# A change to a kernel

A Trainium2 kernel in raw Bass. Each change is traced through the code before it is run; then its result is given, and at the end why.

## The inputs

From the reference program:

~~~python
kernel_name = 'mk_conv_attn_hybrid_d2_conv_nhwc128_r4_942bb1'
~~~

The reference program's inputs, by name, type and shape:

~~~text
x: float32 [16, 56, 56, 32]
L0_conv_norm1_g: float32 [32]
L0_conv_norm1_b: float32 [32]
L0_conv_qkv_w: float32 [96, 32]
L0_conv_qkv_b: float32 [96]
L0_conv_out_w: float32 [32, 32]
L0_conv_out_b: float32 [32]
L0_conv_pe_table: float32 [4, 169]
L0_conv_norm2_g: float32 [32]
L0_conv_norm2_b: float32 [32]
L0_conv_mlp_w1: float32 [128, 32]
L0_conv_mlp_b1: float32 [128]
L0_conv_mlp_w2: float32 [32, 128]
L0_conv_mlp_b2: float32 [32]
L1_attn_Wq: float32 [32, 32]
L1_attn_bq: float32 [32]
L1_attn_Wk: float32 [32, 32]
L1_attn_bk: float32 [32]
L1_attn_Wv: float32 [32, 32]
L1_attn_bv: float32 [32]
L1_ffn_gate_w: float32 [16, 32]
L1_ffn_gate_b: float32 [16]
L1_ffn_weight1: float32 [16, 33, 128]
L1_ffn_weight2: float32 [16, 129, 32]
~~~

## The kernel

This version passes the check below. Parts that the changes do not touch are left out, as marked.

~~~python
from contextlib import ExitStack
import numpy as np
import concourse.bass as bass
from concourse import mybir
F32 = mybir.dt.float32
F16 = mybir.dt.float16
ALU = mybir.AluOpType
ACT = mybir.ActivationFunctionType
AX_X = mybir.AxisListType.X
B, H, W, C = 16, 56, 56, 32
S = H * W
WS, SHIFT, NH = 7, 3, 4
HD = C // NH
HIDDEN = 4 * C
L = WS * WS
GB = 4
G = B // GB
NC = H // WS
CT = WS * W
NU = W // WS // 2
HALO = H + SHIFT
SP = W // 2
PI = S // SP
T = 128
NT = -(-S // T)
TL = S - (NT - 1) * T
KN = 448
NK = S // KN
QC = 4 * T
NQ = -(-S // QC)
E, TOP, EH = 16, 8, 128
DEPTH = 4
LAG = 2
PB = 8
NEG = -3.0e38
VS_REP, VS_FOLD, VS_BV = 1, 5, 6
VS_GN = VS_BV + 2 + 2 * G
VS_STAGE0 = VS_GN + 2
CONST = {}
# ... lines 40 to 44 left out
NCONST = _at
# ... lines 46 to 48 left out
    def put(name, value):
        at, w = CONST[name]
        c[:, at:at + w] = value
# ... lines 52 to 72 left out
def conv_attention_moe(nc, a, cst_d, out):
    ctx = ExitStack()
    with ctx:
        ctx.enter_context(nc.allow_non_contiguous_dma("small weights, token rows"))
        def sb(name, shape, dt=F32):
            return ctx.enter_context(nc.sbuf_tensor(name, shape, dt))
        def sem(name):
            return ctx.enter_context(nc.semaphore(name))
        xa_d = nc.dram_tensor("xa_scratch", (B * C, S), F32, kind="Internal").ap()
        res_d = nc.dram_tensor("res_scratch", (B * C, S), F32, kind="Internal").ap()
# ... lines 83 to 111 left out
        ARENA = 21600
        arena = sb("arena", [128, ARENA])
        at = [0]
        def carve(n, parts=128):
            v = arena[0:parts, at[0]:at[0] + n]
            at[0] += n
            assert at[0] <= ARENA
            return v
# ... lines 120 to 139 left out
        xa = carve(CT)
        rt = carve(CT)
        at[0] = 0
        xr = carve(S, 96)
        q2 = [carve(S // 2).bitcast(F16) for _ in range(2)]
        k2 = [carve(S // 2).bitcast(F16) for _ in range(2)]
        hi = carve(KN).bitcast(F16).rearrange("p (i n) -> p i n", i=2)
        pk = carve(DEPTH * 2 * QC).rearrange("p (i n) -> p i n", i=DEPTH)
        vf = [carve(NT * C).rearrange("p (t n) -> p t n", t=NT) for _ in range(2)]
        ua = carve(QC)
        res = [carve(NT * C).rearrange("p (t c) -> p t c", t=NT) for _ in range(2)]
        mxp = carve(4 * 8).rearrange("p (t n) -> p t n", t=4)
        mq = carve(8)
        rden = carve(8)
        oa = carve(2 * 4 * C).rearrange("p (i t c) -> p i t c", i=2, t=4)
        lnc = carve(NT * C).rearrange("p (t c) -> p t c", t=NT)
        lnq = carve(NT * C).rearrange("p (t c) -> p t c", t=NT)
        lnv = carve(5 * NT).rearrange("p (i t) -> p i t", i=5)
# ... lines 158 to 173 left out
        ps = ctx.enter_context(nc.psum_tensor("ps", [128, 8, 512], F32))
        def cv(name, parts=128, at_=0):
            o, w = CONST[name]
            return cst[at_:at_ + parts, o:o + w]
# ... lines 178 to 197 left out
        att = {n: sem("attn_" + n) for n in (
            "load", "prod", "hi", "vprod", "vcopy", "score1", "mxp", "maxall", "mrow", "mcopy", "score2", "exp",
            "av", "acopy", "out", "rden", "o", "tok", "ln", "ss", "xf", "ring")}
# ... lines 201 to 204 left out
        VB_, PT_, XB, YB, ZB = 2, 3, 5, 6, 7
        x_d = a["x"].rearrange("b h w c -> b (h w) c")
        out_d = out.rearrange("b h w c -> b (h w) c")
        def col(v):
            return v.rearrange("(n o) -> n o", o=1)
        def image(g, row, rows):
            return ximg[:, bass.ds(g * HALO + row, rows), :]
        def tile_rows(t):
            return T if t < NT - 1 else TL
        def chunk_tiles(c):
            return range(4 * c, min(4 * c + 4, NT))
        def chunk_cols(c):
            return min(QC, S - QC * c)
        steps2 = []
        for c in range(NQ - 1):
            for t in range(0, NT - 1, 2):
                steps2.append((c, [(t, 0), (t + 1, QC)], [(T, 0, 2, QC)]))
            steps2.append((c, [(NT - 1, 0)], [(TL, 0, 1, QC)]))
        per = QC // TL
        steps2.append((NQ - 1, [(t, TL * t) for t in range(2 * per)], [(T, 0, 2, QC)]))
        steps2.append((NQ - 1, [(t, TL * (t - 2 * per)) for t in range(2 * per, NT)], [(T, 0, 1, QC), (TL, 1, 1, TL)]))
        NSTEP = len(steps2)
        assert NT == 3 * per + 1 and NSTEP % DEPTH == 0
        first_of = [[x[0] for x in steps2].index(c) for c in range(NQ)]
        last_of = [first_of[c + 1] - 1 for c in range(NQ - 1)] + [NSTEP - 1]
        def sums_at(x):
            y = x - LAG
            k = (y + (NSTEP if y < 0 else 0)) - first_of[steps2[y][0]]
            if k == NT // 2:
                return [y]
            return [y - 1, y] if k % 2 else []
        summed_at = [x + LAG for x in last_of]
        out_at = [x + LAG + 1 for x in last_of]
        over_at = [x + LAG + 2 for x in last_of]
        def chunks_at(when, x):
            return [(c, 0) for c in range(NQ) if when[c] == x] + [(c, 1) for c in range(NQ) if when[c] == x + NSTEP]
        NV = -(-NT // 7)
        FP = NK * NT
        lead = [("proj", n) for n in range(2 * NK)] + [("value", n) for n in range(NV)] + \
               [("max", k) for k in range(NK * 4)]
        jobs = [("max", k) for k in range(NK * 4, FP)] + lead
        NJ = len(jobs)
        def jobs_until(x):
            return min(NJ, NJ * (x + 1) // (NSTEP - 3))
        def jobs_at(x, last):
            part = range(jobs_until(x - 1) if x else 0, jobs_until(x))
            return [(j, *jobs[j]) for j in part if not (last and j >= FP - 28)]
        turn_at = {}
        for c in range(1, NQ):
            need = min(NK * 4 * (c + 1), FP) - 28
            turn_at[min(x for x in range(NSTEP) if jobs_until(x) >= need) + 1] = c
        turn_at[min(x for x in range(NSTEP) if jobs_until(x) >= NJ) + 1] = NQ
        assert all(x <= (first_of + [NSTEP])[c] - 1 for x, c in turn_at.items()) and len(turn_at) == NQ
        LN_AT = 8
        NX = -(-NT // 4)
        weights = 5 + 2 + 9 * GB + 1 + 12 + 2 + PB
        @block.sync
        def _(sp):
            sp.dma_start(cst[:, :], cst_d).then_inc(s_cst, 16)
            count = [0]
            def load(dst, src):
                sp.dma_start(dst, src).then_inc(s_w, 16)
                count[0] += 1
            def load_input(g):
                if g:
                    sp.wait_ge(s_xorder, g)
                sp.dma_start(xin.rearrange("p b n c -> p b (n c)"), x_d[GB * g:GB * (g + 1)].rearrange("b (p n) c -> p b (n c)", p=PI))\
                  .then_inc(s_xin, 16)
# ... lines 273 to 313 left out
            def load_image(b):
                if isinstance(b, int):
                    xa_i, res_i = xa_b[b], res_b[b]
                else:
                    xa_i, res_i = (v[bass.ds(b, 1)].rearrange("o p n -> (o p) n") for v in (xa_b, res_b))
                sp.dma_start(xr[0:C, :], xa_i).then_inc(att["load"], 16)
                sp.dma_start(xr[2 * C:3 * C, :], res_i).then_inc(att["load"], 16)
# ... lines 321 to 337 left out
        def _(pool):
# ... lines 339 to 347 left out
            def subtract(v, u):
                i = u % 2
                pool.wait_ge(conv["max"], v + 1)
                s3 = sc[0:113, i, :].rearrange("p (m k) -> p m k", k=L)
                pool.tensor_tensor(s3, s3, mx[0:113, i, :].rearrange("p (m o) -> p m o", o=1)
                                   .broadcast_to([113, GB * NH, L]), ALU.subtract).then_inc(conv["sub"], 1)
            def probabilities(v, u):
                i = u % 2
                pool.wait_ge(conv["rsum"], v + 1)
                pool.tensor_tensor(pr[0:113, i, :].rearrange("p (m k) -> p m k", k=64)[:, :, 0:L],
                                   ex[0:113, i, :].rearrange("p (m k) -> p m k", k=L),
                                   mx[0:113, 2 + i, :].rearrange("p (m o) -> p m o", o=1)
                                   .broadcast_to([113, GB * NH, L]), ALU.mult).then_inc(conv["prob"], 1)
            def residual(n):
                pool.wait_ge(ln[2]["norm"], n + 1)
                if not (isinstance(n, int) and n == 0):
                    pool.wait_ge(conv["stored"], n * 32)
                pool.tensor_tensor(rt[:, :], t1[:, :], xa[:, :], ALU.add).then_inc(conv["rt"], 1)
            def chunk(it, post=True, pre=True):
                for u in range(NU):
                    v = it * NU + u
                    if u + 1 < NU or pre:
                        probabilities(v + 1, u + 1)
                    if u == 0 and post:
                        residual(it - 2)
                    if u + 2 < NU or pre:
                        subtract(v + 2, u + 2)
# ... lines 375 to 386 left out
            def slot(b):
                return 0 if isinstance(b, int) and b == B - 1 else b + 1
            def tokens(b, p, c):
                k, rows = len(chunk_tiles(c)), tile_rows(4 * c)
                i = (NQ * p + c) % 2
                pool.wait_ge(att["o"], b * NQ + c + 1)
                pool.tensor_tensor(tok[0:rows, bass.ds(slot(b), 1), 4 * c:4 * c + k, :].rearrange("p o t c -> p (o t) c"),
                                   oa[0:rows, i, 0:k, :], res[p][0:rows, 4 * c:4 * c + k, :], ALU.add)\
                    .then_inc(att["tok"], 1)
            def normalize_slot(b):
                k = 0 if isinstance(b, int) and b == B else b
                pool.wait_ge(att["ln"], b * 5 + 5)
                pool.tensor_tensor(lnv[:, 4, :], lnv[:, 3, :], half[:, :], ALU.pow).then_inc(s_pow, 1)
                pool.wait_ge(s_pow, b + 1)
                pool.tensor_tensor(xf[:, :, bass.ds(k, 1), :].rearrange("p t o c -> p (t o) c"), lnc[:, :, :],
                                   lnv[:, 4, :].rearrange("p (t o) -> p t o", o=1).broadcast_to([128, NT, C]),
                                   ALU.mult).then_inc(att["xf"], 1)
            def image_steps(b, p, first=False):
                for x in range(NSTEP):
                    for c, late in chunks_at(out_at, x):
                        if not (late and first):
                            tokens(b - late, (p + late) % 2, c)
                    if x == LN_AT + 12:
                        normalize_slot(b)
# ... lines 411 to 421 left out
        def _(act):
# ... lines 423 to 431 left out
            for g in range(G):
                act.wait_ge(s_xin, 16 * (g + 1))
                if g >= 2:
                    act.wait_ge(s_xt, NK * (g - 1))
                act.activation(xin2[:, g % 2], xin.rearrange("p b n c -> p n b c"), ACT.Copy).then_inc(s_xorder, 1)
            act.wait_ge(s_vec, VS_GN)
            act.activation(gn[:, :, 2], gn[:, :, 1], ACT.Sqrt, bias=cv("eps")[:, 0:1]).then_inc(s_gsd, 1)
            def square(n, k, bank, bias=None):
                act.wait_ge(ln[k]["center"], n + 1)
                if bias is None:
                    act.activation(sq[:, :], ps[:, bank, 0:CT], ACT.Square).then_inc(ln[k]["square"], 1)
                else:
                    act.activation(sq[:, :], ps[:, bank, 0:CT], ACT.Square, bias=bias).then_inc(ln[k]["square"], 1)
            def root(n, k):
                act.wait_ge(ln[k]["var"], n + 1)
                act.activation(sd[:, k, :], ps[:, ZB, 0:CT], ACT.Sqrt, bias=cv("eps")[:, 0:1]).then_inc(ln[k]["std"], 1)
            def exponentials(v, u):
                act.wait_ge(conv["sub"], v + 1)
                act.activation(ex[0:113, u % 2, :], sc[0:113, u % 2, :], ACT.Exp).then_inc(conv["exp"], 1)
            def probs_a(v, u):
                act.wait_ge(conv["ptrans"], 2 * v + 1)
                act.activation(pt[:, u % 2, 0:4 * 113].rearrange("p (n q) -> p n q", q=113),
                               ps[:, PT_, :].rearrange("p (n q) -> p n q", q=128)[:, :, 0:113], ACT.Copy)\
                   .then_inc(conv["pcopy_a"], 1)
            def weighted_copy(v, u):
                act.wait_ge(conv["av"], v + 1)
                at_ = 4 * C * 2 + 2 * L * (u % 2)
                act.activation(oc[:, :].rearrange("p (r w c) -> p w r c", r=WS, c=WS)[:, 2 * u:2 * u + 2],
                               ps[:, VB_, at_:at_ + 2 * L].rearrange("p (w r c) -> p w r c", r=WS, c=WS), ACT.Copy)\
                   .then_inc(conv["oc"], 1)
            def queries(n):
                act.wait_ge(conv["qz"], n * 2 + 1)
                for j in range(GB):
                    act.activation(qz[:, j, :], ps[:, YB, 0:CT], ACT.Identity, bias=bv[:, BQM + j:BQM + j + 1],
                                   scale=bv[:, SQM + j:SQM + j + 1])
            def keys(n):
                act.wait_ge(conv["qz"], n * 2 + 2)
                for h in range(NH):
                    last = act.activation(kz[:, h, :], ps[:, ZB, 0:CT], ACT.Identity, bias=bv[:, BKH + h:BKH + h + 1],
                                          scale=cv("head4")[:, h:h + 1])
                last.then_inc(conv["kz"], 1)
            def gelu(n, j):
                act.wait_ge(conv["hid"], n * GB + j + 1)
                act.activation(gh[:, j, :], ps[:, (XB, XB, XB, YB)[j], 0:CT], ACT.Gelu, bias=bv[:, B1:B1 + 1])\
                   .then_inc(conv["gelu"], 1)
# ... lines 477 to 527 left out
            root(G * NC - 1, 1)
            for j in range(GB):
                gelu(G * NC - 1, j)
            square(G * NC - 1, 2, YB)
            root(G * NC - 1, 2)
            def split_or_copy(b, kind, n, j):
                bank = 4 + j % 2
                if kind == "proj":
                    act.wait_ge(att["prod"], b * (2 * NK) + n + 1)
                    act.activation(hi[0:96, n % 2, :], ps[0:96, bank, 0:KN], ACT.Copy).then_inc(att["hi"], 1)
                elif kind == "value":
                    p = par(b)
                    act.wait_ge(att["vprod"], b * NV + n + 1)
                    k = min(7, NT - 7 * n)
                    if n == NV - 1:
                        k -= 1
                        act.activation(vf[p][0:TL, NT - 1, :], ps[0:TL, bank, 2 * C * k:2 * C * k + C], ACT.Copy)
                    src = ps[:, bank, 0:2 * C * k].rearrange("p (t n) -> p t n", n=2 * C)
                    act.activation(vf[p][:, 7 * n:7 * n + k, :], src[:, :, 0:C], ACT.Copy).then_inc(att["vcopy"], 1)
            def max_row(b, p, c):
                n = chunk_cols(c)
                act.wait_ge(att["mrow"], b * NQ + c + 1)
                act.activation(q2[p][96:97, QC * c:QC * c + n], ps[96:97, 7, 0:n], ACT.Copy).then_inc(att["mcopy"], 1)
            def sums_copy(b, c):
                n = chunk_cols(c)
                act.wait_ge(att["av"], b * NSTEP + last_of[c] + 1)
                act.activation(ua[:, 0:n], ps[:, 6, 0:n], ACT.Copy).then_inc(att["acopy"], 1)
            def image_steps(b, p, first=False, last=False):
                par_of[0] = p
                for x in range(NSTEP):
                    act.wait_ge(att["score2"], b * NSTEP + x + 1)
                    if x >= DEPTH or not first:
                        act.wait_ge(att["av"], b * NSTEP + x - DEPTH + 1)
                    for rows, bank, k, n in steps2[x][2]:
                        e = act.activation(
                            pk[0:rows, x % DEPTH, QC * bank:QC * (bank + k)].rearrange("p (k n) -> p k n", k=k)[:, :, 0:n],
                            ps[0:rows, 2 * (x % 2) + bank:2 * (x % 2) + bank + k, 0:n], ACT.Exp, scale=float(C) ** -0.5)
                    e.then_inc(att["exp"], 1)
                    for j, kind, n in jobs_at(x, last):
                        if kind != "max":
                            split_or_copy(b + 1, kind, n, j + NJ * p)
                    if x in turn_at and not (last and turn_at[x] == NQ):
                        if turn_at[x] == NQ:
                            max_row(b + 1, 1 - p, 0)
                        else:
                            max_row(b, p, turn_at[x])
                    for c, late in chunks_at(summed_at, x):
                        if not (late and first):
                            sums_copy(b - late, c)
            par_of = [1]
            def par(b):
                return 1 - par_of[0]
# ... lines 580 to 591 left out
            for h in range(B // PB):
                for gg in range(2):
# ... lines 594 to 597 left out
                    for n in range(NK):
                        act.wait_ge(moe["logit"], NK * (2 * h + gg) + n + 1)
                        act.activation(lg[64 * gg:64 * gg + 64, KN * n:KN * n + KN], ps[64 * gg:64 * gg + 64, 7, 0:KN],
                                       ACT.Identity, bias=gateb[64 * gg:64 * gg + 64, 0:1]).then_inc(moe["logitc"], 1)
                act.wait_ge(moe["top"], 2 * h + 2)
                act.activation(pe_[:, :], lg[:, :], ACT.Exp, bias=st[:, 0:1], accum_out=st[:, 1:2]).then_inc(moe["exp"], 1)
                for n in range(1, NX, 2):
                    act.wait_ge(moe["mt"], NX * h + n + 1)
# ... lines 606 to 611 left out
        def _(dve):
            steps = [0]
            def step(ins, wait=True):
                steps[0] += 1
                ins.then_inc(s_vec, 1)
                if wait:
                    dve.wait_ge(s_vec, steps[0])
            def bcast(v, n):
                return v.rearrange("p (o c) -> p o c", o=1).broadcast_to([v.shape[0], n, v.shape[1]])
# ... lines 621 to 633 left out
            def mask(name, n):
                return cv(name).rearrange("p (j o) -> p j o", o=1).broadcast_to([128, GB, n])
# ... lines 636 to 687 left out
            def place(n):
                return n // NC, n % NC
            def group_norm(n):
                g, c = place(n)
                mean = gn[:, bass.ds(g, 1), 0]
                rstd = gn[:, bass.ds(g, 1), 3]
                xg3 = xg[:, :].rearrange("p (r c) -> p r c", c=W)
                src = image(g, c * WS, WS)
                dve.tensor_scalar(xg3[:, :, SHIFT:W], src[:, :, 0:W - SHIFT], mean, rstd, ALU.subtract, ALU.mult)
                dve.tensor_scalar(xg3[:, :, 0:SHIFT], src[:, :, W - SHIFT:W], mean, rstd, ALU.subtract, ALU.mult)\
                   .then_inc(conv["xg"], 1)
            def bias_and_max(v, u):
                i = u % 2
                dve.wait_ge(conv["score"], v + 1)
                dve.tensor_tensor(sc[0:113, i, :].rearrange("p (b j n) -> p b j n", b=2, j=2),
                                  ps[0:113, 0:2, 0:2 * NH * L].rearrange("p b (j n) -> p b j n", j=2),
                                  relb[0:113, :, :].rearrange("p (b j h) k -> p b j (h k)", b=1, j=1)
                                  .broadcast_to([113, 2, 2, NH * L]), ALU.add).then_inc(conv["bias"], 1)
                dve.wait_ge(conv["bias"], v + 1)
                dve.tensor_reduce(mx[0:113, i, :], sc[0:113, i, :].rearrange("p (m k) -> p m k", k=L), AX_X, ALU.max)\
                   .then_inc(conv["max"], 1)
            def sums(v, u):
                i = u % 2
                dve.wait_ge(conv["exp"], v + 1)
                dve.tensor_reduce(mx[0:113, 2 + i, :], ex[0:113, i, :].rearrange("p (m k) -> p m k", k=L), AX_X, ALU.add)\
                   .then_inc(conv["sum"], 1)
                dve.wait_ge(conv["sum"], v + 1)
                dve.reciprocal(mx[0:113, 2 + i, :], mx[0:113, 2 + i, :]).then_inc(conv["rsum"], 1)
            def probs_b(v, u):
                dve.wait_ge(conv["ptrans"], 2 * v + 2)
                dve.tensor_copy(pt[:, u % 2, 4 * 113:8 * 113].rearrange("p (n q) -> p n q", q=113),
                                ps[:, PT_ + 1, :].rearrange("p (n q) -> p n q", q=128)[:, :, 0:113])\
                   .then_inc(conv["pcopy_b"], 1)
            def values_copy(v, u):
                dve.wait_ge(conv["vprod"], v + 1)
                dve.tensor_tensor(vs[0:113, u % 2, :].rearrange("p (m a c) -> p m a c", a=2, c=C),
                                  ps[0:113, VB_, 0:2 * GB * C].rearrange("p (m a c) -> p m a c", a=1, c=C)
                                  .broadcast_to([113, 2 * GB, 2, C]),
                                  cv("vhead", 113).rearrange("p (m a c) -> p m a c", m=1, a=2)
                                  .broadcast_to([113, 2 * GB, 2, C]), ALU.mult).then_inc(conv["vcopy"], 1)
            def normalize(n, k, bank, dst):
                dve.wait_ge(ln[k]["std"], n + 1)
                dve.reciprocal(rs[:, k, :], sd[:, k, :]).then_inc(ln[k]["rstd"], 1)
# ... lines 731 to 733 left out
                    def rows(v):
                        return v.rearrange("p (r w c) -> p r w c", r=WS, c=WS)
# ... lines 736 to 742 left out
            def attention_norm(n):
                if not (isinstance(n, int) and n == 0):
                    dve.wait_ge(conv["stored"], n * 32)
                normalize(n, 2, YB, xa[:, :])
            def skip_connection(n):
                g, c = place(n)
                if not (isinstance(n, int) and n == 0):
                    dve.wait_ge(conv["rt"], n)
                dve.wait_ge(conv["y"], n + 1)
                dve.scalar_tensor_tensor(t1[:, :], ps[:, ZB, 0:CT], pv[:, M2B:M2B + 1],
                                         image(g, c * WS + SHIFT, WS).rearrange("p r c -> p (r c)"), ALU.add, ALU.add)\
                   .then_inc(conv["t1"], 1)
# ... lines 755 to 805 left out
            dve.memset(xr[32:33, :], 1.0)
            for p in range(2):
                dve.memset(vf[p][:, NT - 1, :], 0.0)
                last = dve.memset(k2[p][96:97, :], 1.0)
            last.then_inc(s_clear2, 1)
            def consume(b, p, kind, n, j, done):
                bank = 4 + j % 2
                if kind == "proj":
                    dst, m = (q2[p], "lo_q") if n < NK else (k2[p], "lo_k")
                    cols = slice(KN * (n % NK), KN * (n % NK) + KN)
                    dve.wait_ge(att["hi"], b * (2 * NK) + n + 1)
                    dve.scalar_tensor_tensor(dst[0:96, cols], hi[0:96, n % 2, :], cv(m, 96), ps[0:96, bank, 0:KN],
                                             ALU.mult, ALU.add).then_inc(att["ring"], 1)
                elif kind == "value":
                    dve.wait_ge(att["vcopy"], b * NV + n + 1)
                    k = min(7, NT - 7 * n)
                    if n == NV - 1:
                        k -= 1
                        dve.tensor_copy(res[p][0:TL, NT - 1, :], ps[0:TL, bank, 2 * C * k + C:2 * C * (k + 1)])
                    dve.tensor_copy(res[p][:, 7 * n:7 * n + k, :],
                                    ps[:, bank, 0:2 * C * k].rearrange("p (t n) -> p t n", n=2 * C)[:, :, C:2 * C])\
                       .then_inc(att["ring"], 1)
                else:
                    t, m = n // NK, n % NK
                    c = t // 4
                    rows, i = tile_rows(t), t % 4
                    dve.wait_ge(att["score1"], b * FP + n + 1)
                    dve.tensor_reduce(mxp[0:rows, i, m:m + 1], ps[0:rows, bank, 0:KN], AX_X, ALU.max)\
                       .then_inc(att["ring"], 1)
                    if m == NK - 1:
                        dve.wait_ge(att["ring"], done)
                        at_ = 4 * ((NQ * p + c) % 2) + i
                        dve.tensor_reduce(mq[0:rows, at_:at_ + 1], mxp[0:rows, i, 0:NK], AX_X, ALU.max)\
                           .then_inc(att["maxall"], 1)
            def weighted(b, p, c):
                k, rows = len(chunk_tiles(c)), tile_rows(4 * c)
                i = (NQ * p + c) % 2
                o4 = ps[0:rows, 6, 0:(C + 1) * k].rearrange("p (t n) -> p t n", n=C + 1)
                dve.wait_ge(att["out"], b * NQ + c + 1)
                if not (isinstance(b, int) and b == 0 and c < 2):
                    dve.wait_ge(att["tok"], b * NQ + c - 1)
                dve.reciprocal(rden[0:rows, 0:k], o4[:, :, C]).then_inc(att["rden"], 1)
                dve.wait_ge(att["rden"], b * NQ + c + 1)
                rd = rden[0:rows, 0:k].rearrange("p (t o) -> p t o", o=1).broadcast_to([rows, k, C])
                dve.tensor_tensor(oa[0:rows, i, 0:k, :], o4[:, :, 0:C], rd, ALU.mult).then_inc(att["o"], 1)
            def center_slot(b, part):
                k = 0 if isinstance(b, int) and b == B else b
                tb = tok[:, bass.ds(k, 1), :, :].rearrange("p o t c -> p (o t) c")
                if part == 0:
                    if not (isinstance(b, int) and b == 0):
                        dve.wait_ge(att["tok"], b * NQ)
                        dve.wait_ge(att["xf"], b)
                    dve.tensor_reduce(lnv[:, 0, :], tb, AX_X, ALU.add).then_inc(att["ln"], 1)
                elif part == 1:
                    dve.wait_ge(att["ln"], b * 5 + 1)
                    dve.tensor_scalar(lnv[:, 1, :], lnv[:, 0, :], 1.0 / C, None, ALU.mult).then_inc(att["ln"], 1)
                elif part == 2:
                    dve.wait_ge(att["ln"], b * 5 + 2)
                    dve.tensor_tensor(lnc[:, :, :], tb, lnv[:, 1, :].rearrange("p (t o) -> p t o", o=1)
                                      .broadcast_to([128, NT, C]), ALU.subtract).then_inc(att["ln"], 1)
                elif part == 3:
                    dve.wait_ge(att["ln"], b * 5 + 3)
                    dve.tensor_tensor(lnq[:, :, :], lnc[:, :, :], lnc[:, :, :], ALU.mult).then_inc(att["ln"], 1)
                elif part == 4:
                    dve.wait_ge(att["ln"], b * 5 + 4)
                    dve.tensor_reduce(lnv[:, 2, :], lnq[:, :, :], AX_X, ALU.add).then_inc(att["ss"], 1)
                else:
                    dve.wait_ge(att["ss"], b + 1)
                    dve.tensor_scalar(lnv[:, 3, :], lnv[:, 2, :], 1.0 / C, 1e-5, ALU.mult, ALU.add)\
                       .then_inc(att["ln"], 1)
            def image_steps(b, p, first=False, last=False):
                for x in range(NSTEP):
                    for c, late in chunks_at(over_at, x):
                        if not (late and first):
                            weighted(b - late, (p + late) % 2, c)
                    for j, kind, n in jobs_at(x, last):
                        ahead = j >= FP - 28
                        consume(b + 1 if ahead else b, 1 - p if ahead else p, kind, n, j + NJ * p,
                                b * NJ + len(lead) + j + 1)
                    if LN_AT <= x < LN_AT + 12 and (x - LN_AT) % 2 == 0:
                        center_slot(b, (x - LN_AT) // 2)
            for j, (kind, n) in enumerate(lead):
                consume(0, 0, kind, n, j, j + 1)
            image_steps(0, 0, first=True)
            with dve.Fori(0, B // 2 - 1) as i:
# ... lines 891 to 902 left out
            def mwait(ins):
                mstep[0] += 1
                ins.then_inc(moe["mk"], 1)
                dve.wait_ge(moe["mk"], mstep[0])
            for h in range(B // PB):
                for gg in range(2):
                    for n in range(0, NX, 2):
                        dve.wait_ge(moe["xft"], NX * (2 * h + gg) + n + 1)
                        dve.tensor_copy(xft[:, QC * n:QC * n + chunk_cols(n)], ps[:, n, 0:chunk_cols(n)])\
                           .then_inc(moe["xftc_v"], 1)
                dve.wait_ge(moe["logitc"], 2 * NK * (h + 1))
                dve.max(m8[:, :], lg[:, :]).then_inc(moe["top"], 1)
                dve.wait_ge(moe["top"], 2 * h + 1)
                dve.tensor_scalar(st[:, 0:1], m8[:, 0:1], -1.0, None, ALU.mult).then_inc(moe["top"], 1)
                mwait(dve.match_replace(mk[:, :], m8[:, :], lg[:, :], NEG))
                mwait(dve.tensor_tensor(mk[:, :], lg[:, :], mk[:, :], ALU.not_equal))
                dve.wait_ge(moe["exp"], h + 1)
                mwait(dve.reciprocal(st[:, 2:3], st[:, 1:2]))
                mwait(dve.scalar_tensor_tensor(mk[:, :], pe_[:, :], st[:, 2:3], mk[:, :], ALU.mult, ALU.mult))
# ... lines 922 to 946 left out
        def _(pe):
            def ident(n):
                return cv("ident", n)[:, 0:n]
# ... lines 950 to 962 left out
            pe.matmul(ps[:, 4, 3:4], wp[:, 256:384], bv[:, BV:BV + 1], start=True, stop=False)
            pe.matmul(ps[:, 4, 3:4], cv("center"), pv[:, OB:OB + 1], start=False, stop=True).then_inc(s_wb, 1)
            pe.wait_ge(s_vec, VS_BV + 1)
            for g in range(G):
                pe.wait_ge(s_xorder, g + 1)
                for n in range(NK):
                    if g:
                        pe.wait_ge(s_xe, NK * (g - 1) + n + 1)
                    for j in range(4):
                        k = 4 * n + j
# ... lines 973 to 976 left out
            def variance(n, k):
                pe.wait_ge(ln[k]["square"], n + 1)
                pe.matmul(ps[:, ZB, 0:CT], cv("mean"), sq[:, :], start=True, stop=True).then_inc(ln[k]["var"], 1)
            def scores(v, u):
                if not (isinstance(v, int) and v == 0):
                    pe.wait_ge(conv["bias"], v)
                for hf in range(2):
                    w = slice(L * (2 * u + hf), L * (2 * u + hf + 1))
                    for j in range(GB):
                        last = pe.matmul(ps[64 * hf:64 * hf + L, j // 2, NH * L * (j % 2):NH * L * (j % 2 + 1)],
                                         qz[:, j, w], kz[:, :, w], start=True, stop=True)
                last.then_inc(conv["score"], 1)
            def values(v, u, p):
                if not (isinstance(v, int) and v < 2):
                    pe.wait_ge(conv["oc"], v - 1)
                elif v == 1:
                    pe.wait_ge(conv["vcopy"], 1)
                for hf in range(2):
                    w = slice(L * (2 * u + hf), L * (2 * u + hf + 1))
                    for hh in range(2):
                        last = pe.matmul(ps[64 * hh:64 * hh + L, VB_, 128 * hf:128 * hf + 128], xn[:, p, w],
                                         wp[:, 384:512], start=True, stop=True)
                last.then_inc(conv["vprod"], 1)
            def transposes(v, u):
                i = u % 2
                pe.wait_ge(conv["prob"], v + 1)
                for k in range(2):
                    if not (isinstance(v, int) and v == 0):
                        pe.wait_ge(conv[("pcopy_a", "pcopy_b")[k]], v)
                    for n in range(4):
                        m = 4 * k + n
                        last = pe.transpose(ps[:, PT_ + k, 128 * n:128 * n + 113], pr[0:113, i, 128 * m:128 * m + 128],
                                            ident(113))
                    last.then_inc(conv["ptrans"], 1)
# ... lines 1011 to 1025 left out
            def out_projection(n):
                pe.wait_ge(conv["oc"], n * NU + NU)
                pe.matmul(ps[:, XB, 0:CT], wp[:, 256:384], oc[:, :], start=True, stop=True).then_inc(ln[1]["center"], 1)
            def hidden(n, j):
                pe.wait_ge(ln[1]["norm"], n + 1)
                if j in (1, 2):
                    pe.wait_ge(conv["gelu"], n * GB + j)
                pe.matmul(ps[:, (XB, XB, XB, YB)[j], 0:CT], w1f[:, j, :], xn2[:, :], start=True, stop=True)\
                  .then_inc(conv["hid"], 1)
            def mlp_out(n):
                for j in range(GB):
                    pe.wait_ge(conv["gelu"], n * GB + j + 1)
                    last = pe.matmul(ps[C * j:C * (j + 1), ZB, 0:CT], w2t[:, :], gh[:, j, :], start=True, stop=True)
                last.then_inc(conv["y"], 1)
            def center_window(n):
                pe.wait_ge(conv["xg"], n + 1)
                pe.matmul(ps[:, YB, 0:CT], cv("center"), xg[:, :], start=True, stop=True).then_inc(ln[0]["center"], 1)
            def center_sum(n):
                pe.wait_ge(conv["t1"], n + 1)
                pe.matmul(ps[:, YB, 0:CT], cv("center"), t1[:, :], start=True, stop=True).then_inc(ln[2]["center"], 1)
            def project(n, p):
                pe.wait_ge(ln[0]["norm"], n + 1)
                pe.matmul(ps[:, YB, 0:CT], wp[:, 0:128], xn[:, p, :], start=True, stop=True).then_inc(conv["qz"], 1)
                pe.matmul(ps[:, ZB, 0:CT], wp[:, 128:256], xn[:, p, :], start=True, stop=True).then_inc(conv["qz"], 1)
# ... lines 1050 to 1123 left out
                hidden(n, j)
            mlp_out(n)
            center_sum(n)
            variance(n, 2)
            pe.wait_ge(ln[2]["norm"], G * NC)
            def produce(b, p, kind, n, j, done):
                bank = 4 + j % 2
                if not (isinstance(done, int) and done <= 0):
                    pe.wait_ge(att["ring"], done)
                if kind == "proj":
                    if n == 0:
                        pe.wait_ge(att["load"], b * 32 + 32)
                    w = wqr if n < NK else wkr
                    pe.matmul(ps[0:96, bank, 0:KN], w[:, :, :].rearrange("p r c -> p (r c)"),
                              xr[:, KN * (n % NK):KN * (n % NK) + KN], start=True, stop=True).then_inc(att["prod"], 1)
                elif kind == "value":
                    for t in range(7 * n, min(7 * n + 7, NT)):
                        rows = tile_rows(t)
                        last = pe.matmul(ps[0:rows, bank, 2 * C * (t % 7):2 * C * (t % 7 + 1)], xr[:, T * t:T * t + rows],
                                         wva[:, :], start=True, stop=True)
                    last.then_inc(att["vprod"], 1)
                else:
                    t, m = n // NK, n % NK
                    rows = tile_rows(t)
                    pe.matmul(ps[0:rows, bank, 0:KN], q2[p][0:96, T * t:T * t + rows], k2[p][0:96, KN * m:KN * m + KN],
                              start=True, stop=True).then_inc(att["score1"], 1)
            def max_row(b, p, c):
                pe.wait_ge(att["maxall"], b * NT + chunk_tiles(c)[-1] + 1)
                if not (isinstance(b, int) and b == 0 and c == 0):
                    pe.wait_ge(att["mcopy"], b * NQ + c)
                for t in chunk_tiles(c):
                    rows, i = tile_rows(t), t % 4
                    at_ = 4 * ((NQ * p + c) % 2) + i
                    last = pe.matmul(ps[96:97, 7, T * i:T * i + rows], mq[:, at_:at_ + 1], cv("negident")[:, 0:rows],
                                     start=True, stop=True)
                last.then_inc(att["mrow"], 1)
            def second_pass(b, p, x):
                c, tiles, _ = steps2[x]
                n = chunk_cols(c)
                if x == first_of[c]:
                    pe.wait_ge(att["mcopy"], b * NQ + c + 1)
                if not (isinstance(b, int) and b == 0 and x < 2):
                    pe.wait_ge(att["exp"], b * NSTEP + x - 1)
                for t, at_ in tiles:
                    rows = tile_rows(t)
                    last = pe.matmul(ps[0:rows, 2 * (x % 2) + at_ // QC, at_ % QC:at_ % QC + n],
                                     k2[p][0:97, T * t:T * t + rows], q2[p][0:97, QC * c:QC * c + n], start=True, stop=True)
                    if t == tiles[-1][0]:
                        last.then_inc(att["score2"], 1)
                    yield t
            def key_sums(b, p, x):
                c, tiles, _ = steps2[x]
                n = chunk_cols(c)
                pe.wait_ge(att["exp"], b * NSTEP + x + 1)
                if x == first_of[c] and not (isinstance(b, int) and b == 0 and c == 0):
                    pe.wait_ge(att["o"], b * NQ + c)
                for t, at_ in tiles:
                    parts = 4 if t == NT - 1 and n == QC else 1
                    w = n // parts
                    for h in range(parts):
                        g = h if parts > 1 else t % 4
                        last = pe.matmul(ps[C * g:C * (g + 1), 6, w * h:w * h + w], vf[p][:, t, :],
                                         pk[:, x % DEPTH, at_ + w * h:at_ + w * h + w],
                                         start=(t < 4), stop=(t >= NT - 4), skip_group_check=True)
                last.then_inc(att["av"], 1)
            def out_values(b, c):
                pe.wait_ge(att["acopy"], b * NQ + c + 1)
                for q in chunk_tiles(c):
                    rows, i = tile_rows(q), q % 4
                    last = pe.matmul(ps[0:rows, 6, (C + 1) * i:(C + 1) * (i + 1)], ua[:, T * i:T * i + rows], wvo[:, :],
                                     start=True, stop=True)
                last.then_inc(att["out"], 1)
            def step_rest(b, p, x, first=False):
                for c, late in chunks_at(out_at, x):
                    if not (late and first):
                        out_values(b - late, c)
                for y in sums_at(x):
                    if y >= 0:
                        key_sums(b, p, y)
                    elif not first:
                        key_sums(b - 1, 1 - p, y + NSTEP)
            def image_steps(b, p, first=False, last=False):
                for x in range(NSTEP):
                    scores = second_pass(b, p, x)
                    next(scores)
                    for j, kind, n in jobs_at(x, last):
                        ahead = j >= FP - 28
                        produce(b + 1 if ahead else b, 1 - p if ahead else p, kind, n, j + NJ * p,
                                b * NJ + len(lead) + j - 1)
                        next(scores, None)
                    for _ in scores:
                        pass
                    if x in turn_at and not (last and turn_at[x] == NQ):
                        if turn_at[x] == NQ:
                            max_row(b + 1, 1 - p, 0)
                        else:
                            max_row(b, p, turn_at[x])
                    step_rest(b, p, x, first)
            pe.wait_ge(s_clear2, 1)
            for j, (kind, n) in enumerate(lead):
                produce(0, 0, kind, n, j, j - 1)
            max_row(0, 0, 0)
            image_steps(0, 0, first=True)
            with pe.Fori(0, B // 2 - 1) as i:
                image_steps(i * 2 + 1, 1)
                image_steps(i * 2 + 2, 0)
            image_steps(B - 1, 1, last=True)
# ... lines 1231 to 1238 left out
            for h in range(B // PB):
                for gg in range(2):
# ... lines 1241 to 1243 left out
                    for n in range(NX):
                        if gg:
                            pe.wait_ge(moe["xftc_v"], 4 * g)
                            pe.wait_ge(moe["xftc_a"], 3 * g)
                            pe.wait_ge(moe["logitc"], NK * g)
                        for t in chunk_tiles(n):
                            rows = tile_rows(t)
# ... lines 1251 to 1255 left out
                    for n in range(NK):
                        pe.wait_ge(moe["logitc"], NK * g + n)
                        pe.matmul(ps[64 * gg:64 * gg + 64, 7, 0:KN], wgate[:, :, :].rearrange("p j e -> p (j e)"),
                                  xft[:, KN * n:KN * n + KN], start=True, stop=True).then_inc(moe["logit"], 1)
                pe.wait_ge(moe["mk"], 4 * (h + 1))
                for n in range(NX):
# ... lines 1262 to 1267 left out
                pe.wait_ge(moe["mtc_a"], 3 * (h + 1))
                pe.wait_ge(moe["logitc"], 2 * NK * (h + 1))
                for gg in range(2):
                    g = 2 * h + gg
# ... lines 1272 to 1296 left out
_INS = ["x", "L0_conv_norm1_g", "L0_conv_norm1_b", "L0_conv_qkv_w", "L0_conv_qkv_b", "L0_conv_out_w", "L0_conv_out_b",
# ... lines 1298 to 1300 left out
def kernel(**inputs):
# ... lines 1302 to 1305 left out
    for name in _INS:
        v = np.ascontiguousarray(inputs[name])
        arrays[f"in_{name}"] = v
        args[name] = nc.dram_tensor(f"in_{name}", v.shape, mybir.dt.from_np(v.dtype), kind="ExternalInput").ap()
    arrays["constants"] = shape_constants()
    cst = nc.dram_tensor("constants", (128, NCONST), F32, kind="ExternalInput").ap()
    out = nc.dram_tensor("result", (B, H, W, C), F32, kind="ExternalOutput").ap()
# ... lines 1313 to 1316 left out
~~~

## The check

Each version is built for the chip and then run in the instruction-level simulator with its race detector on. The run must end, and the outputs must be finite and agree with the reference within bounds. A version can fail by a data race, a semaphore race, a deadlock, NaN or inf, wrong values, a read of memory that it has not written, or a refusal by the build. The simulator fills memory that was never written with NaN and refuses most reads of bytes that still belong to an earlier tile. The race detector takes semaphore waits and drains, with what follows from them, as order. Queue order serves between TensorE's matmuls and transposes, except in the row-tile case below; on another engine it does not order a compute instruction's write after an earlier compute instruction's read, whatever the distance. It also counts as data races, when nothing orders them, two engines on one PSUM bank and 32-partition quadrant, reads included; two matmuls from different row tiles of one tiling mode into one bank and quadrant; and two Pool instructions in which different Q7 cores both read or both write the same 16 partitions, the cores being counted from each operand's start partition. A wait on an engine's compute instruction covers its earlier compute instructions. Most reads of SBUF or PSUM bytes last written under another tensor's name are refused, padding included.

## Change 1, to the kernel above

~~~diff
--- before.py
+++ after.py
@@ -143,7 +143,7 @@
         xr = carve(S, 96)
         q2 = [carve(S // 2).bitcast(F16) for _ in range(2)]
         k2 = [carve(S // 2).bitcast(F16) for _ in range(2)]
-        hi = carve(KN).bitcast(F16).rearrange("p (i n) -> p i n", i=2)
+        hi = carve(3 * KN // 2).bitcast(F16).rearrange("p (i n) -> p i n", i=3)
         pk = carve(DEPTH * 2 * QC).rearrange("p (i n) -> p i n", i=DEPTH)
         vf = [carve(NT * C).rearrange("p (t n) -> p t n", t=NT) for _ in range(2)]
         ua = carve(QC)
@@ -224,6 +224,15 @@
         steps2.append((NQ - 1, [(t, TL * t) for t in range(2 * per)], [(T, 0, 2, QC)]))
         steps2.append((NQ - 1, [(t, TL * (t - 2 * per)) for t in range(2 * per, NT)], [(T, 0, 1, QC), (TL, 1, 1, TL)]))
         NSTEP = len(steps2)
+        SB = 3
+        units, NUNIT = [], 0
+        for c, tiles, blocks in steps2:
+            units.append([])
+            for rows, bank, k, n in blocks:
+                for m in range(bank, bank + k):
+                    units[-1].append((NUNIT, m, rows, chunk_cols(c) if c < NQ - 1 else n,
+                                      [(t, at_) for t, at_ in tiles if at_ // QC == m]))
+                    NUNIT += 1
         assert NT == 3 * per + 1 and NSTEP % DEPTH == 0
         first_of = [[x[0] for x in steps2].index(c) for c in range(NQ)]
         last_of = [first_of[c + 1] - 1 for c in range(NQ - 1)] + [NSTEP - 1]
@@ -240,18 +249,29 @@
             return [(c, 0) for c in range(NQ) if when[c] == x] + [(c, 1) for c in range(NQ) if when[c] == x + NSTEP]
         NV = -(-NT // 7)
         FP = NK * NT
+        EARLY = 14
         lead = [("proj", n) for n in range(2 * NK)] + [("value", n) for n in range(NV)] + \
                [("max", k) for k in range(NK * 4)]
-        jobs = [("max", k) for k in range(NK * 4, FP)] + lead
+        jobs = [(0, "max", k) for k in range(NK * 4, FP)]
+        fresh = [x for x in lead if x[0] != "max"]
+        for i, x in enumerate(fresh):
+            jobs.insert(EARLY + (NK * (NT - 4) - EARLY) * i // len(fresh) + i, (1, *x))
+        jobs += [(1, "max", k) for k in range(NK * 4)]
         NJ = len(jobs)
         def jobs_until(x):
             return min(NJ, NJ * (x + 1) // (NSTEP - 3))
         def jobs_at(x, last):
             part = range(jobs_until(x - 1) if x else 0, jobs_until(x))
-            return [(j, *jobs[j]) for j in part if not (last and j >= FP - 28)]
+            if last:
+                return [(sum(1 - y[0] for y in jobs[:j]), *jobs[j]) for j in part if not jobs[j][0]]
+            return [(j, *jobs[j]) for j in part]
+        JB = (4, 5, 3)
+        def turn(j, total, banks=3):
+            m = j % banks
+            return m, (j - banks + 1 if j >= banks else -((total - 1 - m) % banks))
         turn_at = {}
         for c in range(1, NQ):
-            need = min(NK * 4 * (c + 1), FP) - 28
+            need = jobs.index((0, "max", min(NK * 4 * (c + 1), FP) - 1)) + 1
             turn_at[min(x for x in range(NSTEP) if jobs_until(x) >= need) + 1] = c
         turn_at[min(x for x in range(NSTEP) if jobs_until(x) >= NJ) + 1] = NQ
         assert all(x <= (first_of + [NSTEP])[c] - 1 for x, c in turn_at.items()) and len(turn_at) == NQ
@@ -531,10 +551,10 @@
             square(G * NC - 1, 2, YB)
             root(G * NC - 1, 2)
             def split_or_copy(b, kind, n, j):
-                bank = 4 + j % 2
+                bank = JB[j % 3]
                 if kind == "proj":
                     act.wait_ge(att["prod"], b * (2 * NK) + n + 1)
-                    act.activation(hi[0:96, n % 2, :], ps[0:96, bank, 0:KN], ACT.Copy).then_inc(att["hi"], 1)
+                    act.activation(hi[0:96, n % 3, :], ps[0:96, bank, 0:KN], ACT.Copy).then_inc(att["hi"], 1)
                 elif kind == "value":
                     p = par(b)
                     act.wait_ge(att["vprod"], b * NV + n + 1)
@@ -555,17 +575,15 @@
             def image_steps(b, p, first=False, last=False):
                 par_of[0] = p
                 for x in range(NSTEP):
-                    act.wait_ge(att["score2"], b * NSTEP + x + 1)
                     if x >= DEPTH or not first:
                         act.wait_ge(att["av"], b * NSTEP + x - DEPTH + 1)
-                    for rows, bank, k, n in steps2[x][2]:
-                        e = act.activation(
-                            pk[0:rows, x % DEPTH, QC * bank:QC * (bank + k)].rearrange("p (k n) -> p k n", k=k)[:, :, 0:n],
-                            ps[0:rows, 2 * (x % 2) + bank:2 * (x % 2) + bank + k, 0:n], ACT.Exp, scale=float(C) ** -0.5)
-                    e.then_inc(att["exp"], 1)
-                    for j, kind, n in jobs_at(x, last):
+                    for w, m, rows, n, _ in units[x]:
+                        act.wait_ge(att["score2"], b * NUNIT + w + 1)
+                        act.activation(pk[0:rows, x % DEPTH, QC * m:QC * m + n], ps[0:rows, w % SB, 0:n], ACT.Exp,
+                                       scale=float(C) ** -0.5).then_inc(att["exp"], 1)
+                    for j, ahead, kind, n in jobs_at(x, last):
                         if kind != "max":
-                            split_or_copy(b + 1, kind, n, j + NJ * p)
+                            split_or_copy(b + ahead, kind, n, j)
                     if x in turn_at and not (last and turn_at[x] == NQ):
                         if turn_at[x] == NQ:
                             max_row(b + 1, 1 - p, 0)
@@ -809,12 +827,12 @@
                 last = dve.memset(k2[p][96:97, :], 1.0)
             last.then_inc(s_clear2, 1)
             def consume(b, p, kind, n, j, done):
-                bank = 4 + j % 2
+                bank = JB[j % 3]
                 if kind == "proj":
                     dst, m = (q2[p], "lo_q") if n < NK else (k2[p], "lo_k")
                     cols = slice(KN * (n % NK), KN * (n % NK) + KN)
                     dve.wait_ge(att["hi"], b * (2 * NK) + n + 1)
-                    dve.scalar_tensor_tensor(dst[0:96, cols], hi[0:96, n % 2, :], cv(m, 96), ps[0:96, bank, 0:KN],
+                    dve.scalar_tensor_tensor(dst[0:96, cols], hi[0:96, n % 3, :], cv(m, 96), ps[0:96, bank, 0:KN],
                                              ALU.mult, ALU.add).then_inc(att["ring"], 1)
                 elif kind == "value":
                     dve.wait_ge(att["vcopy"], b * NV + n + 1)
@@ -878,10 +896,8 @@
                     for c, late in chunks_at(over_at, x):
                         if not (late and first):
                             weighted(b - late, (p + late) % 2, c)
-                    for j, kind, n in jobs_at(x, last):
-                        ahead = j >= FP - 28
-                        consume(b + 1 if ahead else b, 1 - p if ahead else p, kind, n, j + NJ * p,
-                                b * NJ + len(lead) + j + 1)
+                    for j, ahead, kind, n in jobs_at(x, last):
+                        consume(b + ahead, (p + ahead) % 2, kind, n, j, b * NJ + len(lead) + j + 1)
                     if LN_AT <= x < LN_AT + 12 and (x - LN_AT) % 2 == 0:
                         center_slot(b, (x - LN_AT) // 2)
             for j, (kind, n) in enumerate(lead):
@@ -1127,7 +1143,7 @@
             variance(n, 2)
             pe.wait_ge(ln[2]["norm"], G * NC)
             def produce(b, p, kind, n, j, done):
-                bank = 4 + j % 2
+                bank = JB[j % 3]
                 if not (isinstance(done, int) and done <= 0):
                     pe.wait_ge(att["ring"], done)
                 if kind == "proj":
@@ -1162,19 +1178,22 @@
                 n = chunk_cols(c)
                 if x == first_of[c]:
                     pe.wait_ge(att["mcopy"], b * NQ + c + 1)
-                if not (isinstance(b, int) and b == 0 and x < 2):
-                    pe.wait_ge(att["exp"], b * NSTEP + x - 1)
-                for t, at_ in tiles:
-                    rows = tile_rows(t)
-                    last = pe.matmul(ps[0:rows, 2 * (x % 2) + at_ // QC, at_ % QC:at_ % QC + n],
-                                     k2[p][0:97, T * t:T * t + rows], q2[p][0:97, QC * c:QC * c + n], start=True, stop=True)
-                    if t == tiles[-1][0]:
-                        last.then_inc(att["score2"], 1)
-                    yield t
+                for w, m, rows, n, mine in units[x]:
+                    bank, done = turn(w, NUNIT, SB)
+                    if not (isinstance(b, int) and b == 0 and done <= 0):
+                        pe.wait_ge(att["exp"], b * NUNIT + done)
+                    for t, at_ in mine:
+                        rows = tile_rows(t)
+                        last = pe.matmul(ps[0:rows, bank, at_ % QC:at_ % QC + chunk_cols(c)],
+                                         k2[p][0:97, T * t:T * t + rows], q2[p][0:97, QC * c:QC * c + chunk_cols(c)],
+                                         start=True, stop=True)
+                        if t == mine[-1][0]:
+                            last.then_inc(att["score2"], 1)
+                        yield t
             def key_sums(b, p, x):
                 c, tiles, _ = steps2[x]
                 n = chunk_cols(c)
-                pe.wait_ge(att["exp"], b * NSTEP + x + 1)
+                pe.wait_ge(att["exp"], b * NUNIT + units[x][-1][0] + 1)
                 if x == first_of[c] and not (isinstance(b, int) and b == 0 and c == 0):
                     pe.wait_ge(att["o"], b * NQ + c)
                 for t, at_ in tiles:
@@ -1206,10 +1225,9 @@
                 for x in range(NSTEP):
                     scores = second_pass(b, p, x)
                     next(scores)
-                    for j, kind, n in jobs_at(x, last):
-                        ahead = j >= FP - 28
-                        produce(b + 1 if ahead else b, 1 - p if ahead else p, kind, n, j + NJ * p,
-                                b * NJ + len(lead) + j - 1)
+                    for j, ahead, kind, n in jobs_at(x, last):
+                        done = turn(j, len(lead) if isinstance(b, int) and b == 0 else NJ)[1]
+                        produce(b + ahead, (p + ahead) % 2, kind, n, j, b * NJ + len(lead) + done)
                         next(scores, None)
                     for _ in scores:
                         pass
@@ -1221,7 +1239,7 @@
                     step_rest(b, p, x, first)
             pe.wait_ge(s_clear2, 1)
             for j, (kind, n) in enumerate(lead):
-                produce(0, 0, kind, n, j, j - 1)
+                produce(0, 0, kind, n, j, j - 2)
             max_row(0, 0, 0)
             image_steps(0, 0, first=True)
             with pe.Fori(0, B // 2 - 1) as i:
~~~

### Trace

1. Hunks, in the diff's order.
 - `hi` grows from 448 to 672 arena columns, 3 slots.
 - `units` and `NUNIT` number the score blocks one PSUM bank at a time; `SB = 3`.
 - `jobs` becomes (ahead, kind, n); next-image projections and values are spread among the current `max` jobs. `jobs_at`, `JB`, `turn` and `turn_at` follow.
 - ACT: `split_or_copy` uses `JB[j % 3]` and `hi` slot n % 3. Exponentials run per unit from bank w % 3, and `att["exp"]` and `att["score2"]` count units.
 - DVE: `consume` uses three banks, three `hi` slots and new job arguments.
 - PE: `produce`, `second_pass`, `image_steps` and the lead loop wait through `turn` or `j - 2`; `key_sums` waits for the step's last unit.

2. Constants: S=3136, NT=25, TL=64, NK=7, NQ=7, chunk 6 has 64 columns. Chunks 0 to 5 take 13 steps each, chunk 6 takes 2, so NSTEP=80. Units: 6×25+2+2, so NUNIT=154. `lead` is 14+4+28=46, FP=175, NJ=147+18+28=193, as before.

3. Arena: the visible carves end at 9408+672+4096+1600+512+1600+48+256+1600+125=19917 columns of 21600. Lines 158 to 173 may carve more; no fault shows here.

4. Do the score banks get reused too early? For w≥3 the wait is `exp` ≥ b·154+w-2, which covers unit w-3, the last user of bank w%3. At w=0 done = -(153%3)=0, covering unit 153 (bank 0). At w=1 it is -2, covering unit 151 (bank 1); at w=2 it is -1, covering 152 (bank 2). The line `bank, done = turn(w, NUNIT, SB)` closes it. Banks 0 to 2 no longer meet bank 3, which the jobs now own.

5. Exponential shapes: step 78 fills two units of 512 columns from eight 64-column tiles each; step 79 gives (128 rows, 512) and (64 rows, 64). Their sources are fully written before `score2`. `key_sums` waits for `units[x][-1][0] + 1`, the step's last unit. The `pk` slot is still guarded by `att["av"]` at x-4, and PE has issued those sums by step x-1, so no cycle comes from moving that wait first.

6. Job banks: job j waits for ring b·193+46+j-2, covering job j-3. At image 0, j=0 to 2 use total 46; later images use 193; both leave remainder 1 by 3, so done is 0, -2, -1, matching the last users of banks 4, 5 and 3. The lead's `j - 2` also covers job j-3. ACT's reads are covered because DVE increments ring only after `hi` or `vcopy`. This count is sound.

7. `hi` slots: projection n follows n-3 by at least three jobs, so PE's ring wait precedes `prod`, which ACT awaits before overwriting the slot. Between images the old readers are far behind.

8. Does early projection overwrite `q2[1-p]` or `k2[1-p]` still in use? The first is job 14, around step 5. Image b-1's second passes are earlier PE instructions than the projection matmul, and DVE's write waits for `hi`, ACT for `prod`. Values start at job 131, around step 52; `vf[1-p]` was last read by `key_sums` at x=1. `res[1-p]` was last read by Pool's late tokens, and `center_slot` part 0 waits `tok` ≥ b·NQ at x=8. The loading of `xr` is guarded in lines 321 to 337, which are left out.

9. `turn_at`: before fresh item i there are 14+133i//18 current jobs (14, 21, 28, 36, ... 139). Needs are 30, 62, 94, 126, 158, 165, giving steps 12, 25, 38, 51, 64, 66 for c=1 to 6, and 77 for the next image. The limits are 12, 25, 38, 51, 64, 77, 79, so the assertion holds.

10. `mxp` has four slots by `i = tile_rows(t), t % 4`'s second half. Within an image tile t+4 comes over 20 jobs after tile t, so a PE ring wait covers the older reduce before `score1`. What about the border between images? The last fresh item sits after 139 current jobs, so the final eight current jobs, ending with tile 24 m=6, run straight into tile 0 of the next image: `jobs += [(1, "max", k) for k in range(NK * 4)]`. Tile 24 m=6 is job 164 and tile 0 m=0 is job 165. Both have i=0. Formerly 18 projection and value jobs stood between them.

11. Follow DVE there. Job 164 writes `mxp[0:64, 0, 6:7]`, waits for its own ring count, then reads `mxp[0:64, 0, 0:7]` into `mq`, incrementing `maxall`. Job 165 waits `score1`, then writes `mxp[0:128, 0, 0:1]`. The overlap is partitions 0 to 63, column 0. Is the read ordered before that write?
 - PE's job 165 waits for ring 46+b·193+163, covering jobs 0 to 162 only. That leaves job 164's second reduce uncovered.
 - `jobs_until(65)`=193·66//77=165 and `jobs_until(66)`=167, so jobs 165 and 166 are produced in step 66. PE's `max_row(b, p, 6)`, which waits `maxall`, also stands in step 66 but after the jobs.
 - Other DVE waits: `weighted` falls at x=16, 29, 42, 55, 68 and late at 1 and 3; `center_slot` ends by 18. None lies between.
 - PE's step 66 score waits are on ACT's `exp`, and ACT waits there on PE, not on this reduce.
 So the write follows the read by DVE queue order alone. On DVE that does not order a write after an earlier read. Job 166 (m=1) is covered only to job 163, and job 167 (m=2) only through job 164's ring increment, issued before the reduce, so columns 1 and 2 share the fault. Job 168 is covered by job 165's increment.

12. `mq` slots: tile 24 uses (7p+6)%2, next chunk 0 uses (7(1-p))%2, the other half. Chunk 5 had that half, read by PE at step 64, before job 171. No clash. The last image skips lead jobs, and its renumbered j runs 0 to 146, consistent with `turn`.

13. Weighing: bank rotation, unit counts and double buffers hold. The fault is the reuse of `mxp` slot 0 between tile 24 and the next image's tile 0, met in image 0 at step 66 on every schedule, since no wait joins the two DVE instructions. In-order execution would probably keep the values right, but the race detector is forecast to report a data race.

Verdict before the run: it fails with a data race (chance of passing: 6 in 100).

### Result

The version failed with a data race.

~~~text
RaceCondition: Single-core race (core 0)
WRITE(arena) without proper synchronization with prior op READ(arena) which is DVE instruction #1423, but this WRITE is only synchronized with DVE instructions through #1422.
Prior Instruction I-5397 : DVE TensorReduce wait:S[attn_ring]>=211 out=[dt.float32@arena_set+17920:[[21600, 64], [1, 1]]] in=[dt.float32@arena_set+17888:[[21600, 64], [1, 7]]] op=AluOpType.max axis=AxisListType.X  update:S[attn_maxall]++1
Current Instruction I-5399 : DVE TensorReduce wait:S[attn_score1]>=176 out=[dt.float32@arena_set+17888:[[21600, 128], [1, 1]]] in=[dt.float32@ps_set+2048:[[4096, 128], [1, 448]]] op=AluOpType.max axis=AxisListType.X  update:S[attn_ring]++1
~~~

## Trying a fix

Steps 10 and 11 found it. The prior READ, `attn_ring` >= 211 = 46+164+1, is job 164's second reduce; the WRITE, `attn_score1` >= 176 = 175+1, is image 1's tile 0. DVE must await that reduce's `maxall` once, before columns 0 to 2 are rewritten.

~~~diff
--- before.py
+++ after.py
@@ -848,4 +848,6 @@
                     c = t // 4
                     rows, i = tile_rows(t), t % 4
+                    if n == 0 and not (isinstance(b, int) and b == 0):
+                        dve.wait_ge(att["maxall"], b * NT)
                     dve.wait_ge(att["score1"], b * FP + n + 1)
                     dve.tensor_reduce(mxp[0:rows, i, m:m + 1], ps[0:rows, bank, 0:KN], AX_X, ALU.max)\
~~~

Before image b's tile 0, DVE has issued exactly 25b `maxall` increments, so the wait ends on its own earlier instruction and adds no cycle. It orders all later `mxp` writes after tile 24's read, at every image border. Lead jobs of image 0 skip it, and the last image has no ahead jobs. The remaining risk is a second fault hidden by the first, likely in left-out lines such as the `xr` load guard or the waits before the last stage. Chance of passing: 85 in 100.

The patched version passed the check.

The run confirms that the one wait orders the `mxp` rewrite, and that no second fault stood behind it in the simulator; the patched version was not run on a chip. The patch cures the fault and leaves the rest of the change as it was. A `maxall` wait in PE's `produce` would also serve. "before columns 0 to 2" is too wide: column 2 was already ordered. Naming the `xr` guard rested on left-out lines.

## Why change 1 failed

The check's stated rule decides: DVE queue order does not order a write after an earlier read. Before the change, the 18 projection and value jobs between tile 24 and tile 0 protected slot 0, because PE's ring waits for them covered the older reduce.

Chip harm is unclear, since no chip run is shown: the Trainium skill, on the Vector engine, measures stale data for a same-engine read-after-write, while this fault is a write after a read; its PSUM page calls the VectorE queue strict FIFO.

The trace in hindsight. The forecast was right, and steps 10 and 11 decided it. Step 11 has one false part: "columns 1 and 2 share the fault". Column 2 is job 167, produced in step 67, after PE's `max_row(b, p, 6)` in step 66 has waited `maxall` for tile 24's second reduce, so only jobs 165 and 166 are exposed. Step 13's remark that values would probably stay right is a guess, not run. Steps 3 and 8 rested in part on left-out lines (other carves, the loading of `xr`); the patched version's pass supports both in simulation.

To carry over. When jobs are reordered, recheck every reused buffer for the uses that become neighbours, at image borders too, and look for a wait that orders the new write after the old read: the waits of the jobs that once stood between them may have given that order.
